# A change to a kernel

A Trainium2 kernel in raw Bass. Each change is traced through the code before it is run; then its result is given, and at the end why.

## The inputs

From the reference program:

~~~python
kernel_name = 'mk_decoder_postln_d1_seqx_r8_51a411'
~~~

The reference program's inputs, by name, type and shape:

~~~text
x: float32 [4, 256, 256]
ctx_512: float32 [4, 256, 64]
L0_attn_Wq: float32 [256, 256]
L0_attn_Wk: float32 [256, 64]
L0_attn_Wv: float32 [256, 64]
L0_attn_Wo: float32 [256, 256]
L0_xattn_W0: float32 [8, 64, 32]
L0_xattn_a_self0: float32 [8, 32]
L0_xattn_a_neigh0: float32 [8, 32]
L0_xattn_b0: float32 [8, 32]
L0_xattn_W1: float32 [8, 256, 32]
L0_xattn_a_self1: float32 [8, 32]
L0_xattn_a_neigh1: float32 [8, 32]
L0_xattn_b1: float32 [8, 32]
L0_ffn_gate_w: float32 [256, 8]
L0_ffn_gate_b: float32 [8]
L0_ffn_w1: float32 [8, 256, 1024]
L0_ffn_b1: float32 [8, 1024]
L0_ffn_w2: float32 [8, 1024, 256]
L0_ffn_b2: float32 [8, 256]
~~~

## The kernel

This version passes the check below. Parts that the changes do not touch are left out, as marked.

~~~python
from contextlib import ExitStack
import concourse.bass as bass
from concourse import mybir
F32 = mybir.dt.float32
BF16 = mybir.dt.bfloat16
F16 = mybir.dt.float16
U32 = mybir.dt.uint32
I32 = mybir.dt.int32
ALU = mybir.AluOpType
ACT = mybir.ActivationFunctionType
AX = mybir.AxisListType
P = 128
B, S, D = 4, 256, 256
N = B * S
T = N // P
H, HKV, DK = 32, 8, 8
G = H // HKV
GH, GO, FIN = 8, 32, 64
E, F = 8, 1024
SCALE = float(DK) ** -0.5
# ... lines 21 to 23 left out
K_PART = (0, 1, 0, 1, 2, 0)
DATA_ROWS = 8 * len(Q_PART)
MAX_ROWS = 2
# ... lines 27 to 32 stand in the diff
    a = ap.unsqueeze(axis)
    shape = list(a.shape)
    shape[axis] = n
    return a.to_broadcast(shape)
# ... lines 37 to 39 left out
        for L in range(2):
# ... lines 41 to 44 left out
def decoder_layer(nc, t, out):
    with ExitStack() as ctx:
        def sb(name, shape, dt=F32):
            return ctx.enter_context(nc.sbuf_tensor(name, shape, dt))
        def sem(name):
            return ctx.enter_context(nc.semaphore(name))
        ps = ctx.enter_context(nc.psum_tensor("ps", [P, 8, 512], F32))
        SB, EB, PB, OB, MB = (0, 1), (2, 3), (4, 5), 6, 7
        PROJ = (4, 2)
        w1 = sb("w1", [P, E, 2, F])
        w2 = sb("w2", [P, E, 8, D])
        work = sb("work", [P, 8192])
        def carver(area):
            at = [0]
            def carve(shape, dt=F32):
                size = 1
                for n in shape[1:]:
                    size *= n
                words = size if dt in (F32, U32, I32) else size // 2
                ap = area[0:shape[0], at[0]:at[0] + words]
                at[0] += words
                assert at[0] <= area.shape[1], (at[0], shape)
                if dt is not F32:
                    ap = ap.bitcast(dt)
                names = "abcdef"[:len(shape) - 1]
                if len(shape) == 2:
                    return ap
                return ap.rearrange("p (" + " ".join(names) + ") -> p " + " ".join(names),
                                    **{n: v for n, v in zip(names[1:], shape[2:])})
            return carve
        carve = carver(w1[:, :, :, :].rearrange("p e k f -> p (e k f)"))
# ... lines 76 to 90 left out
        carve = carver(w2[:, 2:E].rearrange("p e k f -> p (e k f)"))
# ... lines 92 to 99 left out
        mT = carve([64, 2, S], BF16)
        carve = carver(work[:, :])
        es = carve([P, 2, 2, S])
        Pm = carve([P, 2, 2, S])
        PTg = carve([P, 2, 2, 2, P])
        Mt = carve([P, 2, S])
        feat = carve([P, 2, D])
        z = carve([P, 2, D])
        zm = carve([P, D])
        ze = carve([P, D])
        h1T = carve([P, 2, S])
        w1g = carve([P, 2, D])
        x2T = carve([P, 2, S])
        orv = carve([32, 2, S])
        attnT = carve([P, 2, S])
# ... lines 115 to 125 stand in the diff
        ident = sb("ident", [P, P])
        ident_b = sb("ident_b", [P, P], BF16)
        maskS = sb("maskS", [P, P], BF16)
        maskT = sb("maskT", [P, P], BF16)
        before = sb("before", [P, P], BF16)
        ones_b = sb("ones_b", [P, P], BF16)
        delta8 = sb("delta8", [24, GH])
        delta = sb("delta", [24, GH, S], BF16)
        ctxT = sb("ctxT", [FIN, N])
        w0 = sb("w0", [FIN, D])
# ... lines 136 to 163 left out
        top = sb("top", [P, 2, 8])
        topi = sb("topi", [P, 2, 8], U32)
        topf = sb("topf", [P, 2, 2])
        wsum = sb("wsum", [P, 2])
        wk2 = sb("wk2", [P, T, 2])
# ... lines 169 to 187 left out
        trow = sb("trow", [P, TILES])
        last = sb("last", [P, 1])
# ... lines 190 to 197 stand in the diff
        yd = nc.dram_tensor("y_rows", (TILES * P, D), F32, kind="Internal").ap()
        ld_x0 = sem("ld_x0")
        ld_const, ld_x, ld_w, ld_gat = (sem(n) for n in ("ld_const", "ld_x", "ld_w", "ld_gat"))
        consts_ready = sem("consts_ready")
        ones_ready = sem("ones_ready")
        proj_ready = sem("proj_ready")
        v_ready = sem("v_ready")
# ... lines 205 to 209 left out
        parts_out = [sem(f"parts_out{c}") for c in range(B)]
# ... lines 211 to 221 left out
        wa_ready = sem("wa_ready")
# ... lines 223 to 228 left out
        zneg, zexp = sem("zneg"), sem("zexp")
        h_ready = sem("h_ready")
# ... lines 231 to 237 stand in the diff
        chosen_ready, rank_ready = sem("chosen_ready"), sem("rank_ready")
        slots_ready, scattered = sem("slots_ready"), sem("scattered")
# ... lines 240 to 249 stand in the diff
        uses = misc_uses()
        def use(*name):
# ... lines 252 to 254 left out
        def norm_x1(b):
            return max(2 * b - 1, 0)
        def norm_x2(b):
            return min(2 * b + 2, 2 * B - 1)
        def wait(eng, sm, value):
            if not isinstance(value, int) or value > 0:
                eng.wait_ge(sm, value)
# ... lines 262 to 268 left out
        def _(sp):
            xT_rows = t["xT"].rearrange("(k p) n -> p k n", p=P)
            sp.dma_start(xT[:, :, 0:S], xT_rows[:, :, 0:S]).then_inc(ld_x0, 16)
            sp.dma_start(wq[:, :, :], t["wq"].rearrange("(k p) n -> p k n", p=P)).then_inc(ld_x0, 16)
            sp.dma_start(wk[:, :, :], t["wk"].rearrange("(k p) n -> p k n", p=P)).then_inc(ld_x0, 16)
            sp.dma_start(xT[:, :, S:N], xT_rows[:, :, S:N]).then_inc(ld_x, 16)
# ... lines 275 to 282 left out
            sp.dma_start(bvec[:, 0, :], t["avec"][4, :].partition_broadcast(P)).then_inc(ld_gat, 16)
            sp.dma_start(bvec[:, 1, :], t["avec"][5, :].partition_broadcast(P)).then_inc(ld_gat, 16)
# ... lines 285 to 291 stand in the diff
                sp.wait_ge(rem_a, 4 * (c + 1))
                sp.wait_ge(part_a, 4 * (c + 1))
                for par in range(2):
                    sp.dma_start(qd[c, par].rearrange("a (e p) h n -> (p h) (a e) n", e=2),
                                 qp[64 * par:64 * par + 64, c].rearrange("p a e n -> p (a e) n")
                                 ).then_inc(parts_out[c], 16)
                    sp.dma_start(kd[c, par].rearrange("a (e p) h n -> (p h) (a e) n", e=2),
                                 kp[16 * par:16 * par + 16, c].rearrange("p a e n -> p (a e) n")
                                 ).then_inc(parts_out[c], 16)
            def stacks(b):
                sp.wait_ge(parts_out[b], 4 * 16)
# ... lines 303 to 311 left out
            def max_rows(b):
                sp.wait_ge(mt_free, b + 1)
                for par in range(2):
                    for part in range(MAX_ROWS):
                        r = 64 * par + DATA_ROWS + part
                        q0 = 32 * par + 16 * part
                        sp.dma_start(QS[r:r + 1, b % 2, :, :], mT[q0:q0 + 16, b % 2, :]).then_inc(maxrows_in[b], 16)
            w1_rows = t["w1"].rearrange("e (k p) f -> e p k f", p=P)
            w2_rows = t["w2"].rearrange("e (k p) d -> e p k d", p=P)
            sp.wait_ge(ones_ready, 1)
            parts(0)
# ... lines 323 to 359 stand in the diff
                return sp.value_load(tab[0:1, bass.ds(n + TILES, 1)], min_val=0, max_val=E * SLOT_ROWS - P)
            def load_tile(n, par):
                wait(sp, x_turned, n - 1)
                sp.dma_start(xg[:, par, :], xd[bass.ds(tile_row(n), P), :]).then_inc(xg_in[par], 16)
            def store_tile(n, par):
                sp.wait_ge(y_out, n + 1)
                sp.dma_start(yd[bass.ds(n * P, P), :], ys[:, par, :]).then_inc(y_stored[par], 16)
# ... lines 367 to 383 left out
            for half in range(2):
                sp.wait_ge(out_ready, half + 1)
                sp.dma_start(out_rows[:, 4 * half:4 * half + 4, :], outs[:, 4 * half:4 * half + 4, :]).then_inc(stored, 16)
            sp.wait_ge(stored, 32)
        @block.gpsimd
        def _(pool):
# ... lines 390 to 395 left out
            nc.gpsimd.memset(mhalf[:, :], -0.5).then_inc(pool_step, 1)
            pool.wait_ge(ld_const, 16 * 6)
            nc.gpsimd.tensor_copy(ident_b[:, :], ident[:, :]).then_inc(consts_ready, 1)
            nc.gpsimd.tensor_copy(maskS[:, :], cmask[:, 0, :]).then_inc(consts_ready, 1)
            nc.gpsimd.tensor_copy(maskT[:, :], cmask[:, 1, :]).then_inc(consts_ready, 1)
            nc.gpsimd.tensor_copy(before[:, :], umat[:, :]).then_inc(consts_ready, 1)
# ... lines 402 to 407 stand in the diff
                at = slice(at, at + n)
                pool.wait_ge(var_ready, k + 1)
                nc.gpsimd.tensor_scalar(vare[:, at], mv[:, at, 1], EPS, None, ALU.add).then_inc(pool_step, 1)
                steps[0] += 1
                pool.wait_ge(pool_step, steps[0])
                nc.gpsimd.tensor_tensor(rstd[:, at], vare[:, at], mhalf[:, at], ALU.pow).then_inc(rstd_ready, 1)
            def windows(b):
                if b >= 2:
                    pool.wait_ge(pv_done, HKV * (b - 1))
                nc.gpsimd.tensor_copy(blocks[b % 2][:, :, 24:32],
                                      V[:, 2 * b:2 * b + 2].rearrange("p t g d -> p (t g) d")).then_inc(vw_ready, 1)
            pool.wait_ge(v_done, 1)
# ... lines 420 to 428 stand in the diff
                pool.wait_ge(slots_ready, b + 1)
                for i in range(2):
                    for k in range(2):
# ... lines 432 to 444 stand in the diff
            bias_tile(21, 1)
            bias_tile(22, 0)
            pool.wait_ge(y_stored[0], 8 * (TILES + 1))
            pool.wait_ge(y_stored[1], 8 * (TILES - 1))
            pool.wait_ge(y_full, TILES)
            pool.wait_ge(yslots_ready, 1)
            for i in range(T):
                for k in range(2):
                    nc.gpsimd.indirect_dma_start(
                        out=yg[:, i, k, :], out_offset=None, in_=yd,
                        in_offset=bass.IndirectOffsetOnAxis(ap=yslot[:, i, k:k + 1], axis=0)).then_inc(gathered[i // 4], 16)
# ... lines 456 to 458 left out
        def _(act):
            act.dma_start(ident[:, :], t["ident"]).then_inc(ld_const, 16)
# ... lines 461 to 465 left out
            def split(c):
                for part in range(2):
                    for kind, dst in enumerate((qp[:, c], kp[:, c])):
# ... lines 469 to 472 left out
                        nc.scalar.activation(dst[:, part], rot[0:(P, 32)[kind], kind], ACT.Copy).then_inc(part_a, 1)
# ... lines 474 to 476 left out
            act.wait_ge(v_ready, 1)
            nc.scalar.activation(V[:, :, :, :], ps[:, MB, :].rearrange("p (t g d) -> p t g d", t=T, g=HKV),
                                 ACT.Copy).then_inc(v_done, 1)
            def exps(b, g, units=range(SLOTS)):
                for u in units:
# ... lines 482 to 485 left out
                    nc.scalar.activation(PT[:, g % 2, u, :], ps[:, SB[k % 2], :], ACT.Exp,
                                         scale=SCALE).then_inc(t_free, 1)
            def copy_maxima(b):
                act.wait_ge(mt_full, b + 1)
                nc.scalar.activation(mT[:, b % 2, :], ps[0:64, OB, 0:S // 2].bitcast(BF16), ACT.Copy).then_inc(mt_free, 1)
            def misc_copy(dst, src, *name):
                act.wait_ge(misc_full, turned(*name) + 1)
                nc.scalar.activation(dst, src, ACT.Copy).then_inc(misc_free, 1)
            misc = ps[:, MB, :].rearrange("p (a d) -> p a d", a=2)
            def slope(gl, q):
# ... lines 496 to 499 left out
                nc.scalar.activation(es[:, q % 2].rearrange("p a j -> p (a j)"), ps[:, EB[q % 2], :], ACT.Copy,
                                     scale=0.2).then_inc(e_fifth, 1)
            def gexp(gl, q):
# ... lines 503 to 508 left out
                for i in range(2):
                    ins = nc.scalar.activation(Pm[:, q % 2, i, :], es[:, q % 2, i, :], ACT.Exp,
                                               bias=nmx[:, q % 2, i:i + 1],
                                               accum_out=psums[:, it, 2 * hp + i:2 * hp + i + 1])
                ins.then_inc(p_ready, 1)
            def pt_copy(gl, q):
                n = gl * 8 + q
                act.wait_ge(pt_full, gl * PTU + 2 + q + 1)
                if n >= 2:
# ... lines 518 to 523 stand in the diff
                for q in range(10):
                    if 1 <= q <= 8:
                        gexp(gl, q - 1)
# ... lines 527 to 533 left out
                    if q >= 2:
                        pt_copy(gl, q - 2)
                    if more:
# ... lines 537 to 542 stand in the diff
                        elif q == 4:
                            route_exp(b - 1)
# ... lines 545 to 564 left out
            for b in range(B):
                steps(b, 0)
# ... lines 567 to 573 left out
                steps(b, 1)
                if b + 1 < B:
# ... lines 576 to 593 stand in the diff
            gelu_tile(21, 1)
            gelu_tile(22, 0)
        @block.vector
        def _(dve):
            chain = [0]
            def link(ins):
                chain[0] += 1
                ins.then_inc(dve_step, 1)
                dve.wait_ge(dve_step, chain[0])
            dve.wait_ge(ld_const, 16 * 6)
            def rotate(c):
                kinds = ((P, ropeq, qp[:, c]), (32, ropek, kp[:, c]))
                dve.wait_ge(proj_ready, c + 1)
                for kind, (rows, table, dst) in enumerate(kinds):
                    src = ps[0:rows, PROJ[c % 2] + kind, :].rearrange("p (e n) -> p e n", e=2)
# ... lines 609 to 612 left out
                    nc.vector.tensor_tensor(r_[:, 1], s_[:, 0], c_[:, 1], ALU.add).then_inc(rot_done, 1)
                for part in range(2):
                    for kind, (rows, table, dst) in enumerate(kinds):
                        r_ = rot[0:rows, kind]
                        dve.wait_ge(part_a, 4 * c + 2 * part + kind + 1)
# ... lines 618 to 624 left out
            for L in range(2):
                for k in range(1 if L == 0 else 2):
                    rows = FIN if L == 0 else P
                    w = w0[:, :] if L == 0 else w1g[:, k, :]
                    for i in range(2):
                        o = wa0[:, 8 * i:8 * i + 8] if L == 0 else wa1[:, k, 8 * i:8 * i + 8]
                        nth = 2 * (L + k) + i
                        if nth:
                            dve.wait_ge(wa_ready, nth)
                        link(nc.vector.tensor_tensor(watmp[0:rows, :], w, avec[0:rows, 2 * L + i, :], ALU.mult))
                        nc.vector.tensor_reduce(o, watmp[0:rows, :].rearrange("p (h o) -> p h o", h=GH), AX.X, ALU.add
                                                ).then_inc(wa_ready, 1)
# ... lines 637 to 654 left out
            def normalise(b, g):
# ... lines 656 to 658 left out
                nc.vector.tensor_tensor(attnT[32 * (g % 4):32 * (g % 4) + 32, g // 4, :], ps[lo:lo + 32, OB, 0:S],
                                        orv[:, g % 2, :], ALU.mult).then_inc(o_free, 1)
            def norm_in(src, at, n=2):
                for i in range(n):
                    nc.vector.bn_stats(stats[:, at + i, :], src[:, i, :]).then_inc(dve_step, 1)
# ... lines 664 to 680 left out
            def attn_norm(b):
                norm_out(norm_x1(b), x1[:, b % 2], res[:, 0], 0).then_inc(x1_ready, 1)
# ... lines 683 to 689 left out
            def graph_norm(b):
                norm_out(norm_x2(b), x2[:, 2 * b:2 * b + 2, :], res[:, 1], 2).then_inc(x2_ready, 1)
                dve.wait_ge(x2_ready, b + 1)
            def sn_parts(gl):
# ... lines 694 to 698 left out
                nc.vector.tensor_tensor(snr[:, :, :, :], sn, snp[:, :, :, 0, :], ALU.subtract).then_inc(pt_free, 1)
# ... lines 700 to 709 left out
            def mask_max(gl, q):
# ... lines 711 to 723 left out
                nc.vector.tensor_scalar(nmx[:, q % 2, :], mx[:, q % 2, :], -1.0, None, ALU.mult).then_inc(masked, 1)
            def elu_in(b, L, it):
# ... lines 726 to 728 left out
                nc.vector.tensor_tensor(z[:, it, :].rearrange("p (h o) -> p h o", h=GH),
                                        ps[:, MB, 0:D].rearrange("p (h o) -> p h o", h=GH),
                                        bc(grv[:, :], 2, GO), ALU.mult).then_inc(misc_free, 1)
# ... lines 732 to 734 left out
            def elu_out(gl, it):
                dve.wait_ge(zexp, 2 * gl + it + 1)
                nc.vector.scalar_tensor_tensor(out=z[:, it, :], in0=ze[:, :], scalar=-1.0, in1=z[:, it, :],
                                               op0=ALU.add, op1=ALU.max).then_inc(h_ready, 1)
            def steps(b, L):
# ... lines 740 to 764 left out
            def route_logits(b):
                dve.wait_ge(logit_ready, b + 1)
                nc.vector.tensor_tensor(lg[:, :, :], ps[:, OB, 0:2 * E].rearrange("p (t e) -> p t e", t=2),
                                        bc(gb[:, :], 1, 2), ALU.add).then_inc(logits_read, 1)
                dve.wait_ge(logits_read, b + 1)
                link(nc.vector.tensor_reduce(lmax[:, :], lg[:, :, :], AX.X, ALU.max))
                link(nc.vector.tensor_tensor(lg[:, :, :], lg[:, :, :], bc(lmax[:, :], 2, E), ALU.subtract))
                nc.vector.tensor_copy(lmax[:, :], lmax[:, :]).then_inc(lexp_in, 1)
            def route_choose(b):
                dve.wait_ge(lexp, b + 1)
                link(nc.vector.tensor_reduce(lsum[:, :], prob[:, :, :], AX.X, ALU.add))
                link(nc.vector.reciprocal(lsum[:, :], lsum[:, :]))
                link(nc.vector.tensor_tensor(prob[:, :, :], prob[:, :, :], bc(lsum[:, :], 2, E), ALU.mult))
                for i in range(2):
                    link(nc.vector.max(top[:, i, :], prob[:, i, :]))
                    link(nc.vector.max_index(topi[:, i, :], top[:, i, :], prob[:, i, :]))
# ... lines 781 to 787 stand in the diff
            def route_slots(b):
                dve.wait_ge(rank_ready, b + 1)
                link(nc.vector.tensor_tensor(pos[:, :, :], ps[:, OB, 0:2 * E].rearrange("p (t e) -> p t e", t=2),
                                             bc(run[:, :], 1, 2), ALU.add))
                nc.vector.tensor_tensor(run[:, :], run[:, :], ps[:, OB, 2 * E:3 * E], ALU.add).then_inc(ranks_read, 1)
                link(nc.vector.tensor_tensor(pos[:, :, :], pos[:, :, :], bc(stride_e, 1, 2), ALU.add))
                for i in range(2):
                    link(nc.vector.tensor_tensor(ohp[:, i], oh[:, 2 * b + i], bc(pos[:, i, :], 1, 2), ALU.mult))
                link(nc.vector.tensor_reduce(slotf[:, 2 * b:2 * b + 2, :], ohp[:, :, :, :], AX.X, ALU.add))
# ... lines 797 to 799 left out
            def tables():
# ... lines 801 to 816 left out
                nc.vector.tensor_copy(tab[:, 0:TILES], te[:, :]).then_inc(tab_ready, 1)
                nc.vector.tensor_copy(tab[:, TILES:2 * TILES], trow[:, :]).then_inc(tab_ready, 1)
                nc.vector.tensor_copy(tab[:, 2 * TILES:2 * TILES + E], padf[:, :]).then_inc(tab_ready, 1)
# ... lines 820 to 827 left out
            dve.wait_ge(rt_in, 64)
# ... lines 829 to 859 left out
            graph_norm(B - 1)
            route_logits(B - 1)
# ... lines 862 to 896 stand in the diff
                    for i in range(4 * half, 4 * half + 4):
                        ins = nc.vector.scalar_tensor_tensor(out=x2[:, i, :], in0=yg[:, i, k, :], scalar=wk2[:, i, k:k + 1],
                                                             in1=x2[:, i, :], op0=ALU.mult, op1=ALU.add)
                    link(ins)
                h4 = slice(4 * half, 4 * half + 4)
                norm_in(x2[:, h4, :], 4 * half, 4)
                norm_out(2 * B + half, outs[:, h4, :], x2[:, h4, :], 4 * half, 4).then_inc(out_ready, 1)
        @block.tensor
        def _(pe):
            def project(c):
                tok = slice(S * c, S * c + S)
                wait(pe, rot_done, 2 * (c - 1))
# ... lines 909 to 921 left out
                    ins = nc.tensor.matmul(ps[:, MB, 64 * tt:64 * tt + 64], xT[:, k, 128 * tt:128 * tt + 128],
                                           wv[:, k, :], start=(k == 0), stop=(k == 1))
# ... lines 924 to 930 stand in the diff
                lo = 64 * par
                if g == 0 and 0 in units:
                    pe.wait_ge(stacks_in[b], 16 * 24)
                    wait(pe, t_free, b * HKV * SLOTS)
# ... lines 935 to 956 left out
            def turn_maxima(b):
                pe.wait_ge(mparts, b + 1)
                wait(pe, ranks_read, b - 1)
                wait(pe, x1_ready, b)
                dst = ps[0:64, OB, 0:S // 2].bitcast(BF16)
# ... lines 962 to 992 left out
            def values(b, g):
# ... lines 994 to 1000 left out
                for i in range(4):
                    for kt in range(2):
                        at = 64 * (kt * HKV + g) + 24 - 8 * i
                        pt = PT[:, g % 2, i // 2, S * (i % 2):S * (i % 2) + S] if kt == 0 else \
                            PT[:, g % 2, 2, P * i:P * i + P]
                        ins = nc.tensor.matmul(o[:, P * kt:S], VW[:, b % 2, at:at + 64], pt,
                                               start=(i == 0 and kt == 0), stop=(i == 3 and kt == 1),
                                               skip_group_check=True)
# ... lines 1009 to 1027 left out
            def self_neigh(b, L):
                kt, src, _, wa = layer_in(b, L)
# ... lines 1030 to 1032 left out
                wait(pe, pt_free, gl * PTU)
# ... lines 1034 to 1038 left out
            def features(b, L):
                kt, src, w, _ = layer_in(b, L)
                wait(pe, misc_free, use("feat", b, L))
# ... lines 1042 to 1046 left out
            def turn_sn(gl):
                pe.wait_ge(snp_ready, gl + 1)
                pe.wait_ge(pt_free, gl * PTU + 1)
                dst = ps[0:24, PB[1], 0:S].bitcast(BF16).rearrange("p (s n) -> p s n", s=2)
# ... lines 1051 to 1055 left out
            def steps(b, L):
# ... lines 1057 to 1069 left out
                def turn_p(q):
                    pe.wait_ge(p_ready, gl * 8 + q + 1)
                    pe.wait_ge(pt_free, gl * PTU + 1 + q)
                    for i in range(2):
                        for jt in range(2):
                            c0 = 256 * i + 128 * jt
# ... lines 1076 to 1121 left out
            def turn_x2(b):
                pe.wait_ge(x2_ready, b + 1)
# ... lines 1124 to 1141 left out
            pe.wait_ge(rt_in, 64)
            pe.wait_ge(ld_gat, 16 * 9)
            pe.wait_ge(wa_ready, 6)
# ... lines 1145 to 1179 left out
            def turn_x(n, par):
                wait(pe, xgT_ready, n - 1)
                pe.wait_ge(xg_in[par], 8 * (n - par) + 16)
                for k in range(2):
                    ins = nc.tensor.transpose(ps[:, par, 128 * k:128 * k + 128], xg[:, par, 128 * k:128 * k + 128],
                                              ident[:, :])
# ... lines 1186 to 1227 stand in the diff
            turn_h(0, 0)
            step(1, 1)
# ... lines 1230 to 1236 left out
def kernel(**inputs):
# ... lines 1238 to 1251 left out
    arrays = {
# ... lines 1253 to 1256 left out
        "w0": i["xattn_W0"].transpose(1, 0, 2).reshape(FIN, D),
        "w1g": i["xattn_W1"].transpose(1, 0, 2).reshape(D, D),
        "avec": np.stack([i["xattn_" + n].reshape(D) for n in ("a_self0", "a_neigh0", "a_self1", "a_neigh1", "b0", "b1")]),
        "ident": np.eye(P, dtype=f32),
        "cmask": np.stack([above, above.T], 1),
        "ropeq": np.tile(np.repeat(rope, 16, 0), (2, 1, 1)),
        "ropek": np.tile(np.repeat(rope, 4, 0), (2, 1, 1)),
        "umat": (r[:, None] < r[None, :]).astype(f32),
# ... lines 1265 to 1271 stand in the diff
    nc = bacc.Bacc("TRN2", target_bir_lowering=False, num_devices=1)
    t = {}
    for k in arrays:
        arrays[k] = np.ascontiguousarray(arrays[k])
        t[k] = nc.dram_tensor("in_" + k, arrays[k].shape, mb_.dt.from_np(arrays[k].dtype), kind="ExternalInput").ap()
    out = nc.dram_tensor("out_0_dram", (N, D), F32, kind="ExternalOutput").ap()
    decoder_layer(nc, t, out)
    got = run(nc, [{"in_" + k: v for k, v in arrays.items()}], core_ids=[0])
    return got.results[0]["out_0_dram"].reshape(B, S, D)
~~~

## The check

Each version is built for the chip and then run in the instruction-level simulator with its race detector on. The run must end, and the outputs must be finite and agree with the reference within bounds. A version can fail by a data race, a semaphore race, a deadlock, NaN or inf, wrong values, a read of memory that it has not written, or a refusal by the build. The simulator fills memory that was never written with NaN and refuses most reads of bytes that still belong to an earlier tile.

## Change 1, to the kernel above

~~~diff
--- before.py
+++ after.py
@@ -27,6 +27,7 @@
 SLOTS = 3
 SLOT_ROWS = N + P
 TILES = 2 * N // P + E - 1
+UP = 64.0
 AHEAD = 2
 PTU = 10
 def bc(ap, axis, n):
@@ -115,11 +116,22 @@
         wo = carve([P, 2, D])
         carve = carver(work[:, :])
         xg = carve([P, 2, D])
-        xgT = carve([P, 2, 2, P])
-        hs = carve([P, 2, F])
-        gT = carve([P, 2, 8, P])
+        xp = carve([P, 2, 2, 2, P], F16)
+        hid = carve([P, F])
+        gp = carve([P, 2, 2, F], F16)
+        gT = carve([P, 2, 8, 2, P], F16)
         ys = carve([P, 2, D])
-        b2s = carve([P, E, D])
+        selt = carve([16, 2, P], F16)
+        brow = carve([16, F + D], F16)
+        raw67 = work[:, 1024:1024 + 4096].rearrange("p (e k d) -> p e k d", e=2, k=8)
+        braw = work[0:16, 5120:5120 + F + D]
+        W1f = w1[:, :, :, :].rearrange("p e k f -> p (e k f)").bitcast(F16)
+        W1 = W1f.rearrange("p (e k s f) -> p e k s f", e=E, k=2, s=2)
+        W2f = w2[:, :, :, :].rearrange("p e k d -> p (e k d)").bitcast(F16)
+        W2 = W2f.rearrange("p (e k s d) -> p e k s d", e=E, k=8, s=2)
+        w1raw = w2[:, 0:2].rearrange("p e k d -> p e (k d)").rearrange("p e (k f) -> p e k f", k=2)
+        def w2raw(e):
+            return w2[:, e + 2] if e < E - 2 else raw67[:, e - (E - 2)]
         carve = carver(w1[:, :, :, :].rearrange("p e k f -> p (e k f)"))
         yg = carve([P, T, 2, D])
         outs = carve([P, T, D])
@@ -190,8 +202,8 @@
         tab = sb("tab", [P, 2 * TILES + E], I32)
         padf = sb("padf", [P, E])
         zero = sb("zero", [P, D])
-        b1s = sb("b1s", [P, E, 8])
-        b1t = sb("b1t", [P, 2, 8])
+        selc = sb("selc", [16, E + 1])
+        ident_h = sb("ident_h", [P, P], F16)
         qd = nc.dram_tensor("q_parts", (B, 2, 3, 8, 16, S), BF16, kind="Internal").ap()
         kd = nc.dram_tensor("k_parts", (B, 2, 3, 8, 4, S), BF16, kind="Internal").ap()
         xd = nc.dram_tensor("x_rows", (E * SLOT_ROWS, D), F32, kind="Internal").ap()
@@ -231,7 +243,10 @@
         x2_ready = sem("x2_ready")
         dve_step, act_step, pool_step = sem("dve_step"), sem("act_step"), sem("pool_step")
         stored = sem("stored")
-        w1_in, w2a_in, w2b_in, rt_in = sem("w1_in"), sem("w2a_in"), sem("w2b_in"), sem("rt_in")
+        w1_in = [sem(f"w1_in{i}") for i in range(2)]
+        w2_in = [sem(f"w2_in{e}") for e in range(E)]
+        w1_split, w2_high, w2_low, w2_low_d = (sem(n) for n in ("w1_split", "w2_high", "w2_low", "w2_low_d"))
+        rt_in, braw_in, brow_ready = sem("rt_in"), sem("braw_in"), sem("brow_ready")
         x_in1 = [sem(f"x_in1_{i}") for i in range(2)]
         x2_turned, x2T_ready, logits_read, ranks_read = (sem(n) for n in ("x2_turned", "x2T_ready", "logits_read", "ranks_read"))
         logit_ready, lexp_in, lexp = sem("logit_ready"), sem("lexp_in"), sem("lexp")
@@ -240,10 +255,11 @@
         yslots_ready = sem("yslots_ready")
         tab_ready, padded = sem("tab_ready"), sem("padded")
         xg_in, x_turned, xgT_ready = [sem(f"xg_in{i}") for i in range(2)], sem("x_turned"), sem("xgT_ready")
-        h_full, hs_a, hs_d, ht_full = sem("h_full"), sem("hs_a"), sem("hs_d"), sem("ht_full")
-        b1_ready, g_ready, y_full, y_out = (sem(n) for n in ("b1_ready", "g_ready", "y_full", "y_out"))
+        h_full, g_done, gh_done, gl_done, ht_full = (sem(n) for n in ("h_full", "g_done", "gh_done", "gl_done", "ht_full"))
+        gT_a, gT_d = sem("gT_a"), sem("gT_d")
+        xh_ready, ya_ready = sem("xh_ready"), sem("ya_ready")
+        sel_ready, y_full, y_out = (sem(n) for n in ("sel_ready", "y_full", "y_out"))
         y_stored = [sem(f"y_stored{i}") for i in range(2)]
-        b2_in = sem("b2_in")
         gathered = [sem(f"gathered{i}") for i in range(2)]
         zero_ready = sem("zero_ready")
         out_ready = sem("out_ready")
@@ -285,7 +301,7 @@
             sp.dma_start(gw[:, :, :], t["gw"].rearrange("(k p) n -> p k n", p=P)).then_inc(rt_in, 16)
             sp.dma_start(gb[:, :], t["gb"].partition_broadcast(P)).then_inc(rt_in, 16)
             sp.dma_start(rowc[:, :], t["rowc"].partition_broadcast(P)).then_inc(rt_in, 16)
-            sp.dma_start(b1s[:, :, :], t["b1"]).then_inc(rt_in, 16)
+            sp.dma_start(selc[:, :], t["selc"]).then_inc(rt_in, 16)
             for i in range(4):
                 sp.dma_start(avec[:, i, :], t["avec"][i, :].partition_broadcast(P)).then_inc(ld_gat, 16)
             def parts(c):
@@ -323,37 +339,38 @@
             stacks(0)
             parts(1)
             stacks(1)
-            for e in range(2):
-                sp.dma_start(w2[:, e], w2_rows[e]).then_inc(w2a_in, 16)
             max_rows(0)
             parts(2)
             parts(3)
-            for c in range(B):
-                sp.wait_ge(parts_out[c], 4 * 16)
-            sp.wait_ge(v_ready, 1)
-            sp.wait_ge(wa_ready, 6)
-            sp.wait_ge(consts_ready, 5)
-            for e in range(E):
-                sp.dma_start(w1[:, e], w1_rows[e]).then_inc(w1_in, 16)
+            def w1_load(e):
+                wait(sp, w1_split, e - 1)
+                sp.dma_start(w1raw[:, e % 2], w1_rows[e]).then_inc(w1_in[e % 2], 16)
+            w1_load(0)
+            w1_load(1)
             stacks(2)
+            for e in range(2, 5):
+                w1_load(e)
             max_rows(1)
             stacks(3)
+            for e in range(5, E):
+                w1_load(e)
             max_rows(2)
             for b in range(2, B):
                 sp.wait_ge(x1_ready, b - 1)
                 sp.dma_start(x_sb[:, b % 2], x_tok[b]).then_inc(x_in1[b % 2], 16)
             max_rows(3)
             sp.wait_ge(x1_ready, B)
-            for e in range(2, E):
-                sp.dma_start(w2[:, e], w2_rows[e]).then_inc(w2b_in, 16)
+            for e in range(E - 2):
+                sp.dma_start(w2raw(e), w2_rows[e]).then_inc(w2_in[e], 16)
+            sp.wait_ge(x2_ready, B)
+            for e in range(E - 2, E):
+                sp.dma_start(w2raw(e), w2_rows[e]).then_inc(w2_in[e], 16)
+            sp.dma_start(braw, t["b12"]).then_inc(braw_in, 16)
             sp.wait_ge(tab_ready, 3)
             sp.wait_ge(zero_ready, 1)
             for e in range(E):
                 row = sp.value_load(tab[0:1, 2 * TILES + e:2 * TILES + e + 1], min_val=0, max_val=E * SLOT_ROWS - P)
                 sp.dma_start(xd[bass.ds(row, P), :], zero[:, :]).then_inc(padded, 16)
-            sp.wait_ge(x2_ready, B)
-            for e in range(E):
-                sp.dma_start(b2s[:, e, :], t["b2"][e, :].partition_broadcast(P)).then_inc(b2_in, 16)
             sp.wait_ge(scattered, 16 * 4 * B)
             sp.wait_ge(padded, 16 * E)
             def tile_row(n):
@@ -402,6 +419,7 @@
             nc.gpsimd.tensor_copy(delta[:, :, :], bc(delta8[:, :], 2, S)).then_inc(consts_ready, 1)
             nc.gpsimd.memset(ones_b[:, :], 1.0).then_inc(consts_ready, 1)
             nc.gpsimd.memset(run[:, :], 0.0).then_inc(consts_ready, 1)
+            nc.gpsimd.tensor_copy(ident_h[:, :], ident[:, :]).then_inc(consts_ready, 1)
             nc.gpsimd.memset(zero[:, :], 0.0).then_inc(zero_ready, 1)
             steps = [1]
             def inverse_root(k, n, at):
@@ -420,9 +438,33 @@
             windows(0)
             inverse_root(norm_x1(0), 2, 0)
             windows(1)
+            def link(ins):
+                steps[0] += 1
+                ins.then_inc(pool_step, 1)
+                pool.wait_ge(pool_step, steps[0])
+            def split_w1(e):
+                if e == 0:
+                    for c in range(B):
+                        pool.wait_ge(parts_out[c], 4 * 16)
+                    pool.wait_ge(v_ready, 1)
+                    pool.wait_ge(wa_ready, 6)
+                pool.wait_ge(w1_in[e % 2], 16 * (e // 2 + 1))
+                raw = w1raw[:, e % 2]
+                link(nc.gpsimd.tensor_scalar(W1[:, e, :, 0, :], raw, UP, None, ALU.mult))
+                nc.gpsimd.scalar_tensor_tensor(out=W1[:, e, :, 1, :], in0=raw, scalar=UP, in1=W1[:, e, :, 0, :],
+                                               op0=ALU.mult, op1=ALU.subtract).then_inc(w1_split, 1)
+            def low_w2(e):
+                pool.wait_ge(w2_high, e + 1)
+                nc.gpsimd.scalar_tensor_tensor(out=W2[:, e, :, 1, :], in0=w2raw(e), scalar=UP, in1=W2[:, e, :, 0, :],
+                                               op0=ALU.mult, op1=ALU.subtract).then_inc(w2_low, 1)
             for b in range(B):
                 if b + 2 < B:
                     windows(b + 2)
+                for e in range(3 * b, min(3 * b + 3, E)):
+                    split_w1(e)
+                if b == B - 1:
+                    for e in range(E - 2):
+                        low_w2(e)
                 if b + 1 < B:
                     inverse_root(norm_x1(b + 1), 2, 0)
                 inverse_root(norm_x2(b), 2, 2)
@@ -432,13 +474,18 @@
                         nc.gpsimd.indirect_dma_start(
                             out=xd, out_offset=bass.IndirectOffsetOnAxis(ap=slot[:, 2 * b + i, k:k + 1], axis=0),
                             in_=x2[:, 2 * b + i, :], in_offset=None).then_inc(scattered, 16)
+            pool.wait_ge(braw_in, 16)
+            pool.wait_ge(rt_in, 64)
+            link(nc.gpsimd.tensor_scalar(braw, braw, UP, None, ALU.mult))
+            link(nc.gpsimd.tensor_copy(brow[:, :], braw))
+            nc.gpsimd.scalar_tensor_tensor(out=brow[:, :], in0=brow[:, :], scalar=selc[:, E:E + 1], in1=braw,
+                                           op0=ALU.mult, op1=ALU.add).then_inc(brow_ready, 1)
             def bias_tile(n, par):
-                wait(pool, g_ready, n - 1)
+                wait(pool, y_full, n - 1)
                 e = pool.value_load(tab[0:1, bass.ds(n, 1)], min_val=0, max_val=E - 1)
-                nc.gpsimd.tensor_copy(b1t[:, par, :], b1s[:, bass.ds(e, 1), :].rearrange("p o k -> p (o k)")
-                                      ).then_inc(b1_ready, 1)
+                nc.gpsimd.tensor_copy(selt[:, par, :], selc[:, bass.ds(e, 1)].to_broadcast([16, P])
+                                      ).then_inc(sel_ready, 1)
             pool.wait_ge(tab_ready, 3)
-            pool.wait_ge(rt_in, 64)
             for n in range(3):
                 bias_tile(n, n % 2)
             tiles_of(pool, bias_tile)
@@ -518,6 +565,13 @@
                     act.wait_ge(agg_done, n - 1)
                 nc.scalar.activation(PTg[:, q % 2].rearrange("p h j i -> p (h j i)"), ps[:, PB[q % 2], :], ACT.Copy
                                      ).then_inc(pt_free, 1)
+            def high_w2(e):
+                act.wait_ge(w2_in[e], 16)
+                act.wait_ge(w1_split, E)
+                if 2 <= e < E:
+                    act.wait_ge(w2_low, min(e, E - 2) - 1)
+                    act.wait_ge(w2_high, e - 1)
+                nc.scalar.activation(W2[:, e, :, 0, :], w2raw(e), ACT.Copy, scale=UP).then_inc(w2_high, 1)
             def steps(b, L):
                 gl = 2 * b + L
                 slope(gl, 0)
@@ -537,6 +591,8 @@
                         exps(b + 1, q + AHEAD, range(2, SLOTS))
                     if L == 0 and b + 1 < B and q == 8:
                         copy_maxima(b + 1)
+                    if b == B - 1 and q >= 4 and q % 2 == 0:
+                        high_w2(3 * L + q // 2 - 2)
                     if L == 0 and b >= 1:
                         if q == 1:
                             copy_x2(b - 1)
@@ -576,18 +632,23 @@
                     copy_feat(b + 1, 0)
             copy_x2(B - 1)
             route_exp(B - 1)
+            act.wait_ge(w2_low, E - 2)
+            high_w2(E - 2)
+            high_w2(E - 1)
             def gelu_tile(n, par):
-                wait(act, ht_full, 2 * n - 2)
-                act.wait_ge(h_full, 2 * n + 1)
-                nc.scalar.activation(hs[:, par, 0:512], ps[:, 2, :], ACT.Copy).then_inc(hs_a, 1)
+                for half in range(2):
+                    cols = slice(512 * half, 512 * half + 512)
+                    act.wait_ge(h_full, 2 * n + half + 1)
+                    wait(act, gl_done, 2 * n + half - 1)
+                    nc.scalar.activation(hid[:, cols], ps[:, 2 + half, :], ACT.Gelu_apprx_tanh, scale=1.0 / UP
+                                         ).then_inc(g_done, 1)
+                    act.wait_ge(g_done, 2 * n + half + 1)
+                    wait(act, ht_full, 2 * n - 2)
+                    nc.scalar.activation(gp[:, par, 0, cols], hid[:, cols], ACT.Copy).then_inc(gh_done, 1)
+                act.wait_ge(ht_full, 2 * n + 1)
                 wait(act, y_full, n - 1)
-                act.wait_ge(b1_ready, n + 1)
-                for k in range(8):
-                    if k % 4 == 0:
-                        act.wait_ge(ht_full, 2 * n + 1 + k // 4)
-                    ins = nc.scalar.activation(gT[:, par, k, :], ps[:, 4 + k // 4, 128 * (k % 4):128 * (k % 4) + 128],
-                                               ACT.Gelu_apprx_tanh, bias=b1t[:, par, k:k + 1])
-                ins.then_inc(g_ready, 1)
+                nc.scalar.activation(gT[:, par, 0:4].rearrange("p k s n -> p (k s n)").bitcast(F32), ps[:, 4, :], ACT.Copy
+                                     ).then_inc(gT_a, 1)
             for n in range(3):
                 gelu_tile(n, n % 2)
             tiles_of(act, gelu_tile)
@@ -781,7 +842,8 @@
                 link(nc.vector.tensor_copy(topf[:, :, :], topi[:, :, 0:2]))
                 link(nc.vector.tensor_tensor(wsum[:, :], top[:, :, 0], top[:, :, 1], ALU.add))
                 link(nc.vector.reciprocal(wsum[:, :], wsum[:, :]))
-                link(nc.vector.tensor_tensor(wk2[:, 2 * b:2 * b + 2, :], top[:, :, 0:2], bc(wsum[:, :], 2, 2), ALU.mult))
+                link(nc.vector.scalar_tensor_tensor(out=wk2[:, 2 * b:2 * b + 2, :], in0=top[:, :, 0:2], scalar=1.0 / UP,
+                                                    in1=bc(wsum[:, :], 2, 2), op0=ALU.mult, op1=ALU.mult))
                 for i in range(2):
                     link(nc.vector.tensor_tensor(oh[:, 2 * b + i], bc(iota_e, 1, 2), bc(topf[:, i, :], 2, E), ALU.is_equal))
                 nc.vector.tensor_tensor(chosen[:, :, :], oh[:, 2 * b:2 * b + 2, 0, :], oh[:, 2 * b:2 * b + 2, 1, :], ALU.add).then_inc(chosen_ready, 1)
@@ -862,35 +924,53 @@
             route_choose(B - 1)
             route_slots(B - 1)
             tables()
-            def x_copy(n, par):
+            for e in range(E - 2, E):
+                dve.wait_ge(w2_high, e + 1)
+                nc.vector.scalar_tensor_tensor(out=W2[:, e, :, 1, :], in0=w2raw(e), scalar=UP, in1=W2[:, e, :, 0, :],
+                                               op0=ALU.mult, op1=ALU.subtract).then_inc(w2_low_d, 1)
+            def x_parts(n, par):
                 wait(dve, h_full, 2 * n - 2)
                 dve.wait_ge(x_turned, n + 1)
-                nc.vector.tensor_copy(xgT[:, par].rearrange("p k n -> p (k n)"), ps[:, par, 0:D]).then_inc(xgT_ready, 1)
-            def h_copy(n, par):
-                wait(dve, ht_full, 2 * n - 2)
-                dve.wait_ge(h_full, 2 * n + 2)
-                nc.vector.tensor_copy(hs[:, par, 512:F], ps[:, 3, :]).then_inc(hs_d, 1)
-            def y_add(n, par):
+                src = ps[:, par, 0:D].rearrange("p (k n) -> p k n", k=2)
+                nc.vector.tensor_copy(xp[:, par, :, 0, :], src).then_inc(xh_ready, 1)
+                dve.wait_ge(xh_ready, n + 1)
+                nc.vector.tensor_tensor(xp[:, par, :, 1, :], src, xp[:, par, :, 0, :], ALU.subtract).then_inc(xgT_ready, 1)
+            def low_half(n, par, half):
+                cols = slice(512 * half, 512 * half + 512)
+                dve.wait_ge(gh_done, 2 * n + half + 1)
+                nc.vector.tensor_tensor(gp[:, par, 1, cols], hid[:, cols], gp[:, par, 0, cols], ALU.subtract
+                                        ).then_inc(gl_done, 1)
+            def g_copy(n, par):
+                dve.wait_ge(ht_full, 2 * n + 2)
+                wait(dve, y_full, n - 1)
+                nc.vector.tensor_copy(gT[:, par, 4:8].rearrange("p k s n -> p (k s n)").bitcast(F32), ps[:, 5, :]
+                                      ).then_inc(gT_d, 1)
+            def y_copy(n, par):
                 wait(dve, y_stored[par], 8 * (n - par))
                 dve.wait_ge(y_full, n + 1)
-                e = dve.value_load(tab[0:1, bass.ds(n, 1)], min_val=0, max_val=E - 1)
-                nc.vector.tensor_tensor(ys[:, par, :], ps[:, 6 + par, 0:D],
-                                        b2s[:, bass.ds(e, 1), :].rearrange("p o d -> p (o d)"), ALU.add).then_inc(y_out, 1)
+                nc.vector.tensor_copy(ys[:, par, :], ps[:, 6 + par, 0:D]).then_inc(ya_ready, 1)
+                dve.wait_ge(ya_ready, n + 1)
+                nc.vector.tensor_tensor(ys[:, par, :], ys[:, par, :], ps[:, 6 + par, D:2 * D], ALU.add).then_inc(y_out, 1)
             def step(n, par):
-                x_copy(n + 1, 1 - par)
-                h_copy(n, par)
-                y_add(n - 1, 1 - par)
-            dve.wait_ge(b2_in, 16 * E)
-            x_copy(0, 0)
-            x_copy(1, 1)
-            h_copy(0, 0)
+                x_parts(n + 1, 1 - par)
+                low_half(n, par, 0)
+                low_half(n, par, 1)
+                y_copy(n - 1, 1 - par)
+                g_copy(n, par)
+            x_parts(0, 0)
+            x_parts(1, 1)
+            low_half(0, 0, 0)
+            low_half(0, 0, 1)
+            g_copy(0, 0)
             step(1, 1)
             step(2, 0)
             tiles_of(dve, step)
             step(21, 1)
-            h_copy(22, 0)
-            y_add(21, 1)
-            y_add(22, 0)
+            low_half(22, 0, 0)
+            low_half(22, 0, 1)
+            y_copy(21, 1)
+            g_copy(22, 0)
+            y_copy(22, 0)
             for half in range(2):
                 dve.wait_ge(gathered[half], 16 * 8)
                 for k in range(2):
@@ -924,7 +1004,7 @@
             ins.then_inc(v_ready, 1)
             project(2)
             project(3)
-            pe.wait_ge(consts_ready, 7)
+            pe.wait_ge(consts_ready, 8)
             pe.wait_ge(v_done, 1)
             def scores(b, g, units=range(SLOTS)):
                 par, gg = g % 2, g // 2
@@ -1186,42 +1266,52 @@
                 ins.then_inc(x_turned, 1)
             def expert(n):
                 return pe.value_load(tab[0:1, bass.ds(n, 1)], min_val=0, max_val=E - 1)
-            w1f = w1[:, :, :, :].rearrange("p e k f -> p (e k f)")
-            w2flat = w2[:, :, :, :].rearrange("p e k d -> p (e k d)")
             def mm1(n, par):
                 e = expert(n)
                 pe.wait_ge(xgT_ready, n + 1)
+                pe.wait_ge(sel_ready, n + 1)
                 for half in range(2):
-                    wait(pe, hs_d if half else hs_a, n)
+                    wait(pe, g_done, 2 * n + half - 1)
+                    cols = slice(512 * half, 512 * half + 512)
+                    nc.tensor.matmul(ps[:, 2 + half, :], selt[:, par, :], brow[:, cols], start=True, stop=False)
                     for k in range(2):
-                        ins = nc.tensor.matmul(ps[:, 2 + half, :], xgT[:, par, k, :],
-                                               w1f[:, bass.ds(e * (2 * F) + (k * F + 512 * half), 512)],
-                                               start=(k == 0), stop=(k == 1))
+                        for xs, ws in ((0, 0), (1, 0), (0, 1)):
+                            ins = nc.tensor.matmul(ps[:, 2 + half, :], xp[:, par, k, xs, :],
+                                                   W1f[:, bass.ds(e * (4 * F) + ((2 * k + ws) * F + 512 * half), 512)],
+                                                   start=False, stop=(k == 1 and ws == 1))
                     ins.then_inc(h_full, 1)
             def turn_h(n, par):
                 for half in range(2):
-                    pe.wait_ge(hs_d if half else hs_a, n + 1)
-                    wait(pe, g_ready, n)
-                    for k in range(4 * half, 4 * half + 4):
-                        ins = nc.tensor.transpose(ps[:, 4 + half, 128 * (k % 4):128 * (k % 4) + 128],
-                                                  hs[:, par, 128 * k:128 * k + 128], ident[:, :])
+                    pe.wait_ge(gl_done, 2 * n + half + 1)
+                    wait(pe, gT_d if half else gT_a, n)
+                    dst = ps[:, 4 + half, :].bitcast(F16).rearrange("p (k s n) -> p k s n", k=4, s=2)
+                    for k in range(4):
+                        for part in range(2):
+                            c0 = 512 * half + P * k
+                            ins = nc.tensor.transpose(dst[:, k, part, :], gp[:, par, part, c0:c0 + P], ident_h[:, :])
                     ins.then_inc(ht_full, 1)
             def mm2(n, par):
                 e = expert(n)
-                pe.wait_ge(g_ready, n + 1)
+                pe.wait_ge(gT_a, n + 1)
+                pe.wait_ge(gT_d, n + 1)
                 wait(pe, y_out, n - 1)
                 for k in range(8):
-                    ins = nc.tensor.matmul(ps[:, 6 + par, 0:D], gT[:, par, k, :],
-                                           w2flat[:, bass.ds(e * (8 * D) + k * D, D)], start=(k == 0), stop=(k == 7))
-                ins.then_inc(y_full, 1)
+                    at = e * (16 * D) + 2 * k * D
+                    nc.tensor.matmul(ps[:, 6 + par, :], gT[:, par, k, 0, :], W2f[:, bass.ds(at, 2 * D)],
+                                     start=(k == 0), stop=(k == 7), skip_group_check=True)
+                    nc.tensor.matmul(ps[:, 6 + par, 0:D], gT[:, par, k, 1, :], W2f[:, bass.ds(at, D)],
+                                     start=False, stop=False, skip_group_check=True)
+                nc.tensor.matmul(ps[:, 6 + par, 0:D], selt[:, par, :], brow[:, F:F + D], start=False, stop=True,
+                                 skip_group_check=True).then_inc(y_full, 1)
             def step(n, par):
                 turn_x(n + 1, 1 - par)
                 mm1(n, par)
                 mm2(n - 1, 1 - par)
                 turn_h(n, par)
-            pe.wait_ge(w1_in, 16 * E)
-            pe.wait_ge(w2a_in, 16 * 2)
-            pe.wait_ge(w2b_in, 16 * (E - 2))
+            pe.wait_ge(w1_split, E)
+            pe.wait_ge(w2_low, E - 2)
+            pe.wait_ge(w2_low_d, 2)
+            pe.wait_ge(brow_ready, 1)
             turn_x(0, 0)
             turn_x(1, 1)
             mm1(0, 0)
@@ -1265,7 +1355,8 @@
         "gw": i["ffn_gate_w"], "gb": i["ffn_gate_b"],
         "rowc": np.concatenate([np.arange(E), np.arange(E) * SLOT_ROWS, np.arange(E) * P,
                                 (np.arange(E)[None, :] < np.arange(E)[:, None]).reshape(-1), np.arange(24)]).astype(f32),
-        "b1": i["ffn_b1"].reshape(E, 8, P).transpose(2, 0, 1), "b2": i["ffn_b2"],
+        "b12": np.tile(np.concatenate([i["ffn_b1"], i["ffn_b2"]], 1), (2, 1)),
+        "selc": np.concatenate([np.tile(np.eye(E), (2, 1)), np.repeat([[0.0], [-1.0]], E, 0)], 1).astype(f32),
         "w1": i["ffn_w1"], "w2": i["ffn_w2"],
         "delta": np.tile(np.eye(GH, dtype=f32), (3, 1)),
     }
~~~

### Trace

1. Hunks in order.
   - `UP = 64.0` added.
   - `work` is recarved: `xp`, `hid`, `gp`, `gT`, `ys`, `selt`, `brow`, plus the raw windows `raw67` and `braw`. There are fp16 views `W1`, `W2` over `w1`, `w2`, and `w1raw` lies in `w2[:, 0:2]`.
   - `b1s`, `b1t` go; `selc`, `ident_h` come.
   - Semaphores: `w1_in` and `w2_in` become lists; the split, g, gT, xh, ya and brow semaphores are added; `b2_in` and `b1_ready` go.
   - SP: `w1` is staged through two slots, `w2` goes to `w2raw(e)`, and `braw` is loaded. The wait on `x2_ready` moves ahead of the wait on `tab_ready`.
   - Pool: `ident_h`, `split_w1`, `low_w2`, `brow`, and `bias_tile` writing `selt`.
   - ACT: `high_w2` and a new `gelu_tile`. DVE: `wk2` scaled by 1/UP, low halves of experts 6 and 7, new tile steps. PE: split matmuls on banks 2 to 7.
   - Host: `b12`, `selc`.

2. Space in `work`, in words. `xg` 0-512, `xp` 512-1024, `hid` 1024-2048, `gp` 2048-4096, `gT` 4096-6144, `ys` 6144-6656, `selt` 6656-6784, `brow` 6784-7424. The limit is 8192, so the carver's assertion holds. `raw67` is 1024-5120. `braw` is partitions 0-15, words 5120-6400, clear of `brow`.

3. Semaphore values for w1 staging. `w1_load(e)` waits `w1_split >= e - 1`, so slot `e % 2` is reloaded after the split of e-2: e=2 waits 1, e=7 waits 6. `split_w1` waits 16, 16, 32, 32, up to 64 on alternating semaphores, and each semaphore has only one load in flight. `split_w1(0)` keeps the waits on `parts_out`, `v_ready` and `wa_ready` that SP had. The old `consts_ready >= 5` wait is replaced by Pool's own wait on `pool_step` in `inverse_root(norm_x1(0), 2, 0)`, which comes after its constant copies. That wait is on a later Pool instruction than the copies, so it shows them complete, and their reads are over before the split writes.

4. Could the staging cycle with attention? `w1_load(4)` needs `w1_split` 3, which Pool gives in b=0 after `windows(2)` and `pv_done >= 8`. `w1_load(5)` needs `w1_split` 4, which Pool gives in b=1 after `slots_ready >= 1`, and `max_rows(2)` queues behind it. The place of `route_slots(0)` relative to the scores that need those rows is in omitted lines. This stays undecided.

5. w2 in place. `W2[:, e]` is 4096 fp16 = 2048 words, exactly `w2[:, e]`, while the raw data of e sits in `w2[:, e+2]`. `high_w2(e)` therefore overwrites the raw data of e-2. It waits `w2_low >= min(e, 6) - 1`: e=2 gives 1, e=5 gives 4, e=6 gives 5. Before e=6 and e=7, `act.wait_ge(w2_low, E - 2)` gives 6. For e=0 and 1 the overwritten bytes are `w1raw`, closed by `act.wait_ge(w1_split, E)`. The buffers are right.

6. Which old tenants lie beneath the raw windows? The attention-phase carve of `work` is printed whole: `es` 0-1024, `Pm` to 2048, `PTg` to 3072, `Mt` to 3584, `feat` to 4096, `z` to 4608, `zm` to 4864, `ze` to 5120, `h1T` to 5632, `w1g` to 6144, `x2T` 6144-6656, `orv` to 7168, `attnT` to 7680, `wo` to 8192. The sum is exactly 8192, so the list is complete. `raw67` covers `Pm` through `ze`. These serve the graph layers, whose result is what `graph_norm(B - 1)` normalises, and `sp.wait_ge(x2_ready, B)` follows that norm.

7. `braw` covers `h1T`, `w1g` and words 6144-6400, which is `x2T[0:16, 0, :]`. Is `x2T` dead when `x2_ready` reaches 4? The printed order says no:
   - DVE raises `x2_ready` in `graph_norm(B - 1)`.
   - PE's `turn_x2(b)` begins with `pe.wait_ge(x2_ready, b + 1)`.
   - ACT then runs `copy_x2(B - 1)` (its body is omitted, but its name, `x2_turned` and `x2T_ready` fit the turned copy into `x2T`), and the router logits come after, with DVE waiting `logit_ready` in `route_logits(B - 1)`.
   
   So the last write and read of `x2T` both follow the event SP waits on.

8. SP after that event: two `w2raw` loads, then `sp.dma_start(braw, t["b12"]).then_inc(braw_in, 16)`. The only wait just before them is `sp.wait_ge(x2_ready, B)`. The earlier waits, `x1_ready >= B` and those of `max_rows(3)`, are older still. None names `x2T_ready`, `logit_ready` or `logits_read`.

9. Did the old kernel have the same overlap? Old `b2s` began at 512+512+2048+2048+512 = 5632 and ran to 7680, also over `x2T`. There `sp.wait_ge(tab_ready, 3)` stood before the load. `tab_ready` is raised in `tables()`, after `route_slots(B - 1)`, hence after `logit_ready` 4 and the last matmul read of `x2T`. That wait now stands below the `braw` load, so its protection is gone.

10. Could queue order hide it? The two 1 MiB loads ahead of `braw` only delay it. The Trainium skill's DMA page says completion on these queues is not FIFO and only a semaphore orders data. Nothing orders this DMA with PE's or ACT's accesses. It may overwrite turned x2 on partitions 0-15, or ACT may overwrite biases. Either way there are two unordered writes and an unordered read of the same SBUF bytes.

11. Expert tiles, briefly. `mm1` waits `g_done` 2n+half-1, the reader of the previous tile in banks 2 and 3. `hid` is guarded by `gl_done` 2n+half-1, `gp` by `ht_full` 2n-2, and `gT` by `y_full` n-1. `mm2(n-1)` needs `gT_a` and `gT_d` at n, produced one step earlier, so the loop does not lock. In `mm2` the first matmul clears and writes all 512 columns, and later ones accumulate in all 512 or in 0:256 with the bits set, as the Trainium skill's PSUM page requires.

12. Bias rows. For row e the `selc` column E is 0, so `brow` is the fp16 high part. For row e+8 it is -1, so `brow` becomes raw minus high. `selt` selects both rows, and their sum is 64 times the bias. The 1/UP in gelu's scale and in `wk2` undoes the factor. Values close.

13. `high_w2(2)` at b=3, L=0, q=8 waits `w2_low >= 1`, and Pool reaches that only after `slots_ready >= 3`. `route_exp(2)` comes at q=4 of the same pass; DVE's placement is omitted. No fault is shown.

14. Weighing. The `braw` load against `x2T` has no ordering on any schedule, and both carves and both waits are printed. Possible locks in steps 4 and 13 rest on unseen lines. The forecast is a data race on words 6144-6400 of `work`, partitions 0-15, between the bias DMA and the last batch's turned x2.

Verdict before the run: it fails with a data race (chance of passing: 7 in 100).

### Result

The version was refused by the build.

~~~text
ValueError: I-596: Engine Pool is invalid for TensorScalarPtr instruction. Must be DVE. A scalar_tensor_tensor runs only on the Vector engine (DVE), and the compiler refuses the program. Use nc.vector.scalar_tensor_tensor
  line 1369, in kernel: decoder_layer(nc, t, out)
  line 405, in decoder_layer: @block.gpsimd
  line 464, in _: split_w1(e)
  line 454, in split_w1: nc.gpsimd.scalar_tensor_tensor(out=W1[:, e, :, 1, :], in0=raw, scalar=UP, in1=W1[:, e, :, 0, :],
~~~

## Trying a fix

The message says that `scalar_tensor_tensor` runs only on the Vector engine. It was raised in `split_w1(e)`, called from the `@block.gpsimd` body; the trace missed it. The change puts that call on `nc.gpsimd` in three places: `split_w1`, `low_w2` and the last write of `brow`; the build stopped at the first. A repair needs the same arithmetic from forms Pool already uses. Scaling `raw` by `UP` in place, then `tensor_copy` and a `tensor_tensor` subtraction, keeps the work, its semaphores and its order on Pool; moving it to DVE would disturb an order partly left out. For `brow`, a broadcast product and an addition serve. Steps 7 to 10 also show the `braw` load overtaking `x2T`'s last use; putting it behind `tab_ready` again cures that.

~~~diff
--- before.py
+++ after.py
@@ -366,6 +366,6 @@
             for e in range(E - 2, E):
                 sp.dma_start(w2raw(e), w2_rows[e]).then_inc(w2_in[e], 16)
+            sp.wait_ge(tab_ready, 3)
             sp.dma_start(braw, t["b12"]).then_inc(braw_in, 16)
-            sp.wait_ge(tab_ready, 3)
             sp.wait_ge(zero_ready, 1)
             for e in range(E):
@@ -451,11 +451,11 @@
                 pool.wait_ge(w1_in[e % 2], 16 * (e // 2 + 1))
                 raw = w1raw[:, e % 2]
-                link(nc.gpsimd.tensor_scalar(W1[:, e, :, 0, :], raw, UP, None, ALU.mult))
-                nc.gpsimd.scalar_tensor_tensor(out=W1[:, e, :, 1, :], in0=raw, scalar=UP, in1=W1[:, e, :, 0, :],
-                                               op0=ALU.mult, op1=ALU.subtract).then_inc(w1_split, 1)
+                link(nc.gpsimd.tensor_scalar(raw, raw, UP, None, ALU.mult))
+                link(nc.gpsimd.tensor_copy(W1[:, e, :, 0, :], raw))
+                nc.gpsimd.tensor_tensor(W1[:, e, :, 1, :], raw, W1[:, e, :, 0, :], ALU.subtract).then_inc(w1_split, 1)
             def low_w2(e):
                 pool.wait_ge(w2_high, e + 1)
-                nc.gpsimd.scalar_tensor_tensor(out=W2[:, e, :, 1, :], in0=w2raw(e), scalar=UP, in1=W2[:, e, :, 0, :],
-                                               op0=ALU.mult, op1=ALU.subtract).then_inc(w2_low, 1)
+                link(nc.gpsimd.tensor_scalar(w2raw(e), w2raw(e), UP, None, ALU.mult))
+                nc.gpsimd.tensor_tensor(W2[:, e, :, 1, :], w2raw(e), W2[:, e, :, 0, :], ALU.subtract).then_inc(w2_low, 1)
             for b in range(B):
                 if b + 2 < B:
@@ -479,6 +479,6 @@
             link(nc.gpsimd.tensor_scalar(braw, braw, UP, None, ALU.mult))
             link(nc.gpsimd.tensor_copy(brow[:, :], braw))
-            nc.gpsimd.scalar_tensor_tensor(out=brow[:, :], in0=brow[:, :], scalar=selc[:, E:E + 1], in1=braw,
-                                           op0=ALU.mult, op1=ALU.add).then_inc(brow_ready, 1)
+            link(nc.gpsimd.tensor_tensor(brow[:, :], brow[:, :], selc[:, E:E + 1].to_broadcast([16, F + D]), ALU.mult))
+            nc.gpsimd.tensor_tensor(brow[:, :], brow[:, :], braw, ALU.add).then_inc(brow_ready, 1)
             def bias_tile(n, par):
                 wait(pool, y_full, n - 1)
~~~

No `scalar_tensor_tensor` is left on Pool. In-place scaling is safe: `w2_high` says ACT has read `w2raw(e)`, and reloads or overwrites wait for `w1_split` or `w2_low`, raised after the linked scaling. The product in `brow` is exact, being zero or minus the high part. `braw` now follows the last use of `x2T`. The risks are mixed dtypes on Pool and the possible locks of steps 4 and 13, which rest on left-out lines. Chance of passing: 66 in 100.

The patched version passed the check.

The run confirms that the build accepts the `tensor_scalar`, `tensor_copy` and `tensor_tensor` forms on Pool and that the whole version passes the check; it was not run on a chip. The patch cures the refusal and keeps the split. It gives up the early `braw` load, which now follows `tab_ready`. That move was not run alone, so the pass does not prove that the race existed.

## Why change 1 failed

The rule comes from the build: an engine may issue only the instruction forms that it accepts, whatever the buffers and waits around them. Before the change the printed Pool arithmetic was plain `tensor_scalar` and `tensor_tensor`, and the printed fused calls, as in `elu_out` and the final combine, were on `nc.vector`, so the question did not arise.

On a chip. The build refuses this version, so no program exists and nothing reaches a chip.

The trace in hindsight. The false step is 14, with the verdict: it forecast a data race, and the build refused the program. Steps 3, 5 and 12 state nothing that the result refutes, but they missed the fault. They followed the waits, overlaps and values of `split_w1`, `low_w2` and `brow`, and did not ask whether Pool may run the operation.

The printed code gave a warning, since the fused form was new on Pool there; the refusal itself comes from the message.

The forecast race of steps 7 to 10 is a separate claim. Its arithmetic recounts correctly: `braw` at 5120-6400 meets `x2T` at 6144-6656. It could not show first, since a build refusal precedes any simulation. The lines that write and read `x2T`, the body of `copy_x2` and the router matmuls, are left out, so it is inferred from names and printed waits that these uses come after `x2_ready`. The locks left open in steps 4 and 13 did not occur in that run.

To carry over. When a change puts an operation on an engine that never issued it in the passing code, check that the engine accepts that instruction form before tracing waits and buffers. In this case `scalar_tensor_tensor` is Vector only.
